# A change to a kernel

A Trainium2 kernel in Tile. Each change is traced through the code before it is run; then its result is given, and at the end why.

## The inputs

From the reference program:

~~~python
kernel_name = 'mk_adaln_d1_jaxref_r4_ba4b26'
_drawn_inputs = setup_inputs
def setup_inputs(seed: int=0):
    np.random.seed(seed)
    _w = jnp.asarray
    def _L0_attn_setup():
        import jax, jax.numpy as jnp
        import numpy as np
        NUM_HEADS = 16
        key = jax.random.key(seed)
        k1, k2, k3, k4 = jax.random.split(key, 4)
        B, N, D = (4, 512, 256)
        inputs = jax.random.normal(k1, (B, N, D), dtype=jnp.float32)
        w_in = jax.random.normal(k2, (3 * D, D), dtype=jnp.float32) * D ** (-0.5)
        w_out = jax.random.normal(k3, (D, D), dtype=jnp.float32) * D ** (-0.5)
        b_out = jax.random.normal(k4, (D,), dtype=jnp.float32) * 0.02
        return {'inputs': inputs, 'w_in': w_in, 'w_out': w_out, 'b_out': b_out}
    _L0_attn_in = _L0_attn_setup()
    def _L0_ffn_setup():
        import jax, jax.numpy as jnp
        import numpy as np
        DIM = 256
        def _reference_tuple_inner(x, W_r, W_k, W_v, mu_r, mu_k):
            B, T, C = x.shape
            x_prev = jnp.concatenate([jnp.zeros((B, 1, C), x.dtype), x[:, :-1, :]], axis=1)
            xr = mu_r * x + (1.0 - mu_r) * x_prev
            xk = mu_k * x + (1.0 - mu_k) * x_prev
            r = jax.nn.sigmoid(jnp.einsum('btc,dc->btd', xr, W_r))
            k = jnp.einsum('btc,dc->btd', xk, W_k)
            k_act = jnp.square(jax.nn.relu(k))
            out = r * jnp.einsum('btc,dc->btd', k_act, W_v)
            new_state = x[:, -1, :]
            return (out, new_state)
        key = jax.random.key(seed)
        ks = jax.random.split(key, 6)
        B, T, C = (8, 512, DIM)
        x = jax.random.normal(ks[0], (B, T, C), dtype=jnp.float32)
        s = 1.0 / np.sqrt(C)
        W_r = jax.random.uniform(ks[1], (C, C), jnp.float32, -s, s)
        W_k = jax.random.uniform(ks[2], (C, C), jnp.float32, -s, s)
        W_v = jax.random.uniform(ks[3], (C, C), jnp.float32, -s, s)
        mu_r = jax.random.uniform(ks[4], (C,), jnp.float32)
        mu_k = jax.random.uniform(ks[5], (C,), jnp.float32)
        return {'x': x, 'W_r': W_r, 'W_k': W_k, 'W_v': W_v, 'mu_r': mu_r, 'mu_k': mu_k}
    _L0_ffn_in = _L0_ffn_setup()
    _L0_c = _w((lambda *s: np.random.randn(*s).astype(np.float32) * 0.05)(8, 256))
    _L0_wmod = _w((lambda *s: np.random.randn(*s).astype(np.float32) * 0.05)(256, 6 * 256) * 256 ** (-0.5))
    _d = {'L0_attn_inputs': _L0_attn_in['inputs'], 'L0_attn_w_in': _L0_attn_in['w_in'], 'L0_attn_w_out': _L0_attn_in['w_out'], 'L0_attn_b_out': _L0_attn_in['b_out'], 'L0_ffn_W_r': _L0_ffn_in['W_r'], 'L0_ffn_W_k': _L0_ffn_in['W_k'], 'L0_ffn_W_v': _L0_ffn_in['W_v'], 'L0_ffn_mu_r': _L0_ffn_in['mu_r'], 'L0_ffn_mu_k': _L0_ffn_in['mu_k'], 'L0_c': _L0_c, 'L0_wmod': _L0_wmod}
    _x0 = _d['L0_attn_inputs']
    _d['L0_attn_inputs'] = jax.random.normal(jax.random.fold_in(jax.random.key(seed), 1), (8, 1024, 256), dtype=_x0.dtype)
    del _x0
    return _d
def setup_inputs(seed=0):
    import zlib
    import numpy as np
    out = dict(_drawn_inputs(seed))
    spreads = {}
    factors = {'L0_attn_b_out': 25.454,
     'L0_ffn_W_r': 8.0,
     'L0_ffn_W_k': 3.02,
     'L0_ffn_W_v': 2.769,
     'L0_ffn_mu_r': 8.0,
     'L0_ffn_mu_k': 5.006}
    for name, (base, spread) in spreads.items():
        noise = np.random.default_rng([zlib.crc32(name.encode()), seed]).standard_normal(out[name].shape)
        drawn = base * np.exp(spread * noise) if base else spread * noise
        out[name] = jnp.asarray(drawn.astype(out[name].dtype))
    for name, factor in factors.items():
        out[name] = (out[name] * factor).astype(out[name].dtype)
    return out
~~~

## The kernel

This version passes the check below. Lines that stand in the diff are not repeated here, as marked.

~~~python
from contextlib import ExitStack
import concourse.bass as bass
import concourse.tile as tile
from concourse import mybir
from concourse.masks import make_identity
from concourse._compat import with_exitstack
F32 = mybir.dt.float32
AF = mybir.ActivationFunctionType
ALU = mybir.AluOpType
AX = mybir.AxisListType
PSUM = bass.MemoryType.PSUM
P = 128
B, N, D = 8, 1024, 256
H, HD = 16, 16
DC = D // P
CW = 512
NC = N // CW
NT = CW // P
HG = 4
NG = H // HG
ST = 32
SP = 8
EPS = 1e-5
SCALE = HD**-0.5
MASKED = -1e30
VW = H * (HD + 1) + ST - HD - 1
KEPT = 6
DIAGONAL = [(0,), (1,), (2, 3)]
STEPS = (
    [(0, i, True) for i in DIAGONAL]
    + [(1, (i,), False) for i in range(NT)]
    + [(1, i, True) for i in DIAGONAL]
)
FIRST, WHOLE, LAST = range(3), range(3, 7), range(7, 10)
LAG = len(STEPS)
GROUP_ENDS = {2: (0, 1, 2), 4: (3, 4), 6: (5, 6), 9: (7, 8, 9)}
@with_exitstack
def adaln_block(
    ctx: ExitStack,
    tc: tile.TileContext,
    x: bass.AP,
    wqk: bass.AP,
    wv: bass.AP,
    wo: bass.AP,
    b_out: bass.AP,
    w_r: bass.AP,
    w_k: bass.AP,
    w_v: bass.AP,
    mu_r: bass.AP,
    mu_k: bass.AP,
    cT: bass.AP,
    wmod: bass.AP,
    out: bass.AP,
):
    nc = tc.nc
    const = ctx.enter_context(tc.tile_pool(name="const", bufs=1))
    sb = ctx.enter_context(tc.tile_pool(name="sb", bufs=1))
    dram = ctx.enter_context(tc.tile_pool(name="dram", bufs=1, space=bass.MemoryType.DRAM))
    ps_t = ctx.enter_context(tc.tile_pool(name="ps_t", bufs=4, space=PSUM))
# ... lines 60 to 80 stand in the diff
    def tokens(ap, b, c):
# ... lines 82 to 99 stand in the diff
    for c in range(DC):
# ... lines 101 to 118 stand in the diff
    wo_sb = load(wo, D, "wo_sb")
    wr_sb = load(w_r, D, "wr_sb")
    wk_sb = load(w_k, D, "wk_sb")
# ... lines 122 to 189 stand in the diff
                start=(c == 0),
                stop=(c == DC - 1),
# ... lines 192 to 211 stand in the diff
        def __call__(self):
            self.f()
    def both(*fs):
        def f():
            for g in fs:
                g()
        return f
    def halves(f):
        return [Item(lambda: f(0)), Item(lambda: f(1))]
    def statistics(xt, S, tag, half):
        if half == 0:
            S["st"] = sb.tile([P, NT, 6], F32, tag="st", bufs=2, name=f"st{tag}")
            S["mv"] = sb.tile([P, NT, 2], F32, tag="mv", bufs=2, name=f"mv{tag}")
# ... lines 225 to 240 stand in the diff
                S["rs"][:, t : t + 1],
                ALU.subtract,
                ALU.mult,
            )
# ... lines 245 to 254 stand in the diff
            bias=modT[:, shift, d, b : b + 1],
            scale=modT[:, scale, d, b : b + 1],
        )
# ... lines 258 to 264 stand in the diff
                    start=(d == 0),
                    stop=(d == DC - 1),
                )
    def prep(b, c):
        S = A[b, c]
        def stats(half):
            statistics(S["xa"], S, f"a{b}_{c}", half)
        def norm(half):
            normalise(S["xa"], S, f"a{b}_{c}", half)
            if half == 0:
# ... lines 275 to 281 stand in the diff
            transposed(S["h"], S["hT"][:, d, :], b, d, SHIFT_A, SCALE_A, f"pta{b}_{c}_{d}")
        def qk(n, half):
# ... lines 284 to 290 stand in the diff
                    start=(d == 0),
                    stop=(d == DC - 1),
# ... lines 293 to 321 stand in the diff
                pv.rearrange("p (t h e) -> p t h e", t=2, e=HD),
            )
        return [
            *halves(stats),
            *halves(norm),
            Item(both(lambda: turn(0), lambda: turn(1)), 1),
            Item(both(lambda: qk(0, 0), lambda: qk(1, 0)), 1),
            Item(both(lambda: v(0), lambda: v(2)), 1),
            Item(both(lambda: qk(0, 1), lambda: qk(1, 1)), 1),
        ]
    def maxima(u, k, half):
        c, tiles, diagonal = STEPS[k]
        V = U[u]
        q, kk = q_of[u % KEPT], k_of[u % KEPT]
        if ("max", c) not in V:
            V["max", c] = sb.tile(
                [P, c + 1, HG * NT], F32, tag=f"max{c}", bufs=2, name=f"max{u}_{c}"
            )
        mx = V["max", c][:, 0 if diagonal else 1]
        js = (2 * half, 2 * half + 1)
        pp = ps_s.tile([P, 2, CW], F32, tag="s", name=f"pp{u}_{k}_{half}")
        parts, at = [], 0
        for i in tiles:
            t = NT - 1 - i if diagonal else i
            n = (t + 1) * P if diagonal else CW
            parts.append((t, slice(at, at + n)))
            at += n
        def products(m):
            if m >= len(parts):
                return
            t, cols = parts[m]
            q0 = c * CW + t * P
# ... lines 354 to 360 stand in the diff
                    start=True,
                    stop=True,
                )
        def largest():
            if diagonal:
# ... lines 366 to 391 stand in the diff
        for i in tiles:
            lo = i * P if diagonal else 0
            parts.append((c * NT + i if diagonal else i, lo, slice(at, at + CW - lo)))
            at += CW - lo
        return parts, at
    def weights(u, k, half):
        c, _, diagonal = STEPS[k]
        V = U[u]
        q, kk = q_of[u % KEPT], k_of[u % KEPT]
        js = (2 * half, 2 * half + 1)
        pw = [ps_t.tile([P, CW], F32, tag="t", name=f"pw{u}_{k}_{j}") for j in js]
        parts, total = parts_of(k)
        def products(m):
            if m >= len(parts):
                return
# ... lines 407 to 413 stand in the diff
                    start=True,
                    stop=True,
                )
# ... lines 417 to 427 stand in the diff
                    compare_op=ALU.is_ge,
                    fill=0.0,
                    base=0,
                    channel_multiplier=-1,
                )
            V["w", k, half] = w
        return products, exponentials
    def attend(u, k):
        c = STEPS[k][0]
        V = U[u]
        b, g = divmod(u, NG)
        po = bank(f"po{u}_{k}")
        parts = [(at, *part) for at in GROUP_ENDS[k] for part in parts_of(at)[0]]
# ... lines 441 to 447 stand in the diff
                    start=m == 0,
                    stop=m == len(parts) - 1,
# ... lines 450 to 458 stand in the diff
        S = A[b, c]
# ... lines 460 to 508 stand in the diff
            normalise(S["x"], S, f"b{b}_{c}", half)
        def turn(d):
# ... lines 511 to 534 stand in the diff
                    S["h2T"][:, d, :CW],
                    ALU.mult,
                    ALU.add,
                )
        def receptance(t0):
# ... lines 540 to 551 stand in the diff
                    start=(d == 0),
                    stop=(d == DC - 1),
                )
# ... lines 555 to 570 stand in the diff
            Item(bias),
            Item(both(lambda: project(0), lambda: project(2)), 1),
            *halves(stats),
            *halves(norm),
            Item(lambda: turn(0), 1),
            Item(lambda: turn(1), 1),
            Item(mix),
            Item(lambda: mixed(0)),
            Item(lambda: mixed(1)),
            Item(both(lambda: receptance(0), lambda: receptance(2)), 1),
            Item(both(lambda: key(0), lambda: key(1)), 1),
            Item(both(lambda: value(0), lambda: value(2)), 1),
        ]
# ... lines 584 to 589 stand in the diff
                parts.append((half, weights(*T, half)))
            if S:
                parts.append((half, maxima(*S, half if alone else 1 - half)))
        for half in range(1 if alone else 2):
            some = [p for at, p in parts if alone or at == half]
            for m in range(2):
                for products, _ in some:
                    products(m)
            for _, after in some:
                after()
        while soon and soon[0][0] <= now:
            soon.pop(0)[1]()
        for f in fill:
            f()
        if T1 and T1[1] in GROUP_ENDS:
            finish(T1, now)
        if S:
# ... lines 607 to 613 stand in the diff
        attend(u, k)
        c = STEPS[k][0]
        if k == ends[u, c][-1]:
# ... lines 617 to 625 stand in the diff
        done = [0] * len(lists)
        for at, slot in enumerate(slots):
            taken = (at - 1) % len(STEPS) in GROUP_ENDS
            lag = [len(a) * (at + 1) / n - d for (a, n), d in zip(lists, done)]
            for n in sorted(range(len(lists)), key=lambda n: -lag[n]):
                items, over = lists[n]
                if done[n] == len(items) or lag[n] <= -1:
                    continue
                f, late = items[done[n]], lag[n] > 2.5 or at >= over - 1
                if f.pe and taken and not late:
                    continue
                if not f.pe and lag[n] <= 0:
                    continue
                taken = taken or f.pe
                slot.append(f)
                done[n] += 1
        for (items, _), d in zip(lists, done):
            slots[-1] += items[d:]
        return slots
    n_fill = NG * len(STEPS)
    units = [(u, k) for u in range(B * NG) for k in range(len(STEPS))]
    order_s, order_t = list(units), list(units)
    y, z = B * NG - 2, B * NG - 1
    order_s[-2 * LAG :] = [
        *[(y, k) for k in (*FIRST, *WHOLE)],
        *[(z, k) for k in FIRST],
        *[(y, k) for k in LAST],
        *[(z, k) for k in (*LAST, *WHOLE)],
    ]
    order_t[-2 * LAG :] = [
        *[(y, k) for k in FIRST],
        *[(z, k) for k in FIRST],
        *[(y, k) for k in (*WHOLE, *LAST)],
        *[(z, k) for k in (*WHOLE, *LAST)],
    ]
    ends = {}
    for u, k in order_t:
        ends.setdefault((u, STEPS[k][0]), []).append(k)
    slots = [[] for _ in range(len(units) + LAG)]
    def fill(items, first, last):
# ... lines 666 to 675 stand in the diff
        before = []
        if b < B - 1:
            two = prep(b + 1, 0), prep(b + 1, 1)
            before = [*two[0][:-1], *two[1][:-1], two[0][-1], two[1][-1]]
        if b < B - 1:
            some = spread([(after, n_fill - 1), (before, n_fill - LAG - 1)])
            for n, fs in enumerate(some):
                slots[at + n] += fs
        else:
# ... lines 685 to 692 stand in the diff
        compare_op=ALU.is_ge,
        fill=MASKED,
# ... lines 695 to 703 stand in the diff
        f()
    modulation(0)
# ... lines 706 to 716 stand in the diff
            order_t[now - LAG - 1] if now > LAG else None,
            order_s[now] if now < len(order_s) else None,
            now,
# ... lines 720 to 727 stand in the diff
    L0_attn_inputs,
    L0_attn_w_in,
    L0_attn_w_out,
    L0_attn_b_out,
    L0_ffn_W_r,
    L0_ffn_W_k,
    L0_ffn_W_v,
    L0_ffn_mu_r,
    L0_ffn_mu_k,
    L0_c,
    L0_wmod,
):
    import numpy as np
    import concourse.bacc as bacc
    from concourse.bass_utils import run_bass_kernel_spmd
    w_in = np.asarray(L0_attn_w_in)
    qk = np.zeros((2, H, ST, D), w_in.dtype)
    qk[:, :, :HD] = w_in[: 2 * D].reshape(2, H, HD, D)
    given = {
        "x": L0_attn_inputs,
        "wqk": qk.reshape(2 * H * ST, D).T,
        "wv": w_in[2 * D :].T,
        "wo": np.asarray(L0_attn_w_out).T,
        "b_out": L0_attn_b_out,
        "w_r": np.asarray(L0_ffn_W_r).T,
        "w_k": np.asarray(L0_ffn_W_k).T,
        "w_v": np.asarray(L0_ffn_W_v).T,
        "mu_r": L0_ffn_mu_r,
        "mu_k": L0_ffn_mu_k,
        "cT": np.asarray(L0_c).T,
        "wmod": L0_wmod,
    }
    nc = bacc.Bacc("TRN2", target_bir_lowering=False, num_devices=1)
    arrays, args = {}, []
    for name, a in given.items():
        a = np.ascontiguousarray(a)
        arrays[f"in_{name}"] = a
        args.append(
            nc.dram_tensor(
                f"in_{name}", a.shape, mybir.dt.from_np(a.dtype), kind="ExternalInput"
            ).ap()
        )
    args.append(nc.dram_tensor("out_0", (B, N, D), F32, kind="ExternalOutput").ap())
    with tile.TileContext(nc) as tc:
        adaln_block(tc, *args)
    r = run_bass_kernel_spmd(nc, [arrays], core_ids=[0])
    return r.results[0]["out_0"]
~~~

## The check

Each version is built for the chip and then run in the instruction-level simulator with its race detector on. The run must end, and the outputs must be finite and agree with the reference within bounds. A version can fail by a data race, a semaphore race, a deadlock, NaN or inf, wrong values, a read of memory that it has not written, or a refusal by the build. The simulator fills memory that was never written with NaN and refuses most reads of bytes that still belong to an earlier tile. Tile gives a tile its slot at its first write; tiles of one tag take their slots in the order in which the code first writes them, while other ready work may be reordered; a deadlock over slots is found when the kernel is built.

## Change 1, to the kernel above

~~~diff
--- before.py
+++ after.py
@@ -60,21 +60,43 @@
     ps_s = ctx.enter_context(tc.tile_pool(name="ps_s", bufs=2, space=PSUM))
     def bank(name):
         return ps_t.tile([P, CW], F32, tag="t", name=name)
-    issued = []
-    def in_order(f):
-        def g(*args, **kwargs):
-            i = f(*args, **kwargs).ins
-            if issued:
-                tc.add_manual_dep(
-                    i,
-                    issued[-1].name,
-                    mybir.DependencyInfo(
-                        mybir.DependencyClass.NoSync, mybir.DependencyReason.DATA
-                    ),
-                    reason="in order",
-                )
-            issued[:] = [i]
-        return g
+    issued = {}
+    strict = [False]
+    class InOrder:
+        def __init__(self, engine, always=False):
+            self.engine, self.always = engine, always
+        def __getattr__(self, name):
+            f = getattr(self.engine, name)
+            def g(*args, **kwargs):
+                made = f(*args, **kwargs)
+                if self.always or strict[0]:
+                    before = issued.get(id(self))
+                    if before:
+                        tc.add_manual_dep(
+                            made.ins,
+                            before.name,
+                            mybir.DependencyInfo(
+                                mybir.DependencyClass.NoSync, mybir.DependencyReason.DATA
+                            ),
+                            reason="in order",
+                        )
+                    issued[id(self)] = made.ins
+                return made
+            return g
+    pe, dve, act = InOrder(nc.tensor, True), InOrder(nc.vector), InOrder(nc.scalar)
+    pool, sync = InOrder(nc.gpsimd), InOrder(nc.sync)
+    clock = [-1]
+    due = []
+    def later(f):
+        if strict[0]:
+            due.append((clock[0] + 1, f))
+        else:
+            f()
+    def transfers():
+        some = [f for at, f in due if at <= clock[0]]
+        due[:] = [d for d in due if d[0] > clock[0]]
+        for f in some:
+            f()
     A = {(b, c): {} for b in range(B) for c in range(NC)}
     G = [dict() for _ in range(B)]
     U = [dict() for _ in range(B * NG)]
@@ -82,18 +104,18 @@
         return ap[b, c * CW : (c + 1) * CW, :].rearrange("(t p) d -> p t d", p=P)
     def load_xa(b, c):
         A[b, c]["xa"] = sb.tile([P, NT, D], F32, tag="xa", name=f"xa{b}_{c}")
-        nc.sync.dma_start(A[b, c]["xa"], tokens(x, b, c))
+        sync.dma_start(A[b, c]["xa"], tokens(x, b, c))
     load_xa(0, 0)
     def load(ap, cols, name):
         t = const.tile([P, DC, cols], F32, tag=name, name=name)
-        nc.sync.dma_start(t, ap.rearrange("(c p) e -> p c e", p=P))
+        sync.dma_start(t, ap.rearrange("(c p) e -> p c e", p=P))
         return t
     scT = load(cT, B, "scT")
     wm = []
     for n, k in enumerate((0, 1, 3, 4)):
         wm.append(sb.tile([P, DC, D], F32, tag="w", bufs=8, name=f"wm{n}"))
         if n < 2:
-            nc.sync.dma_start(
+            sync.dma_start(
                 wm[n], wmod[:, k * D : (k + 1) * D].rearrange("(c p) e -> p c e", p=P)
             )
     padded = []
@@ -101,18 +123,18 @@
         padded.append(
             sb.tile([P, 2 * H, ST], F32, tag=("step", "mix")[c], name=f"padded{c}")
         )
-        nc.sync.dma_start(
+        sync.dma_start(
             padded[c], wqk[c * P : (c + 1) * P, :].rearrange("p (h e) -> p h e", e=ST)
         )
     for n, k in ((2, 3), (3, 4)):
-        nc.sync.dma_start(
+        sync.dma_start(
             wm[n], wmod[:, k * D : (k + 1) * D].rearrange("(c p) e -> p c e", p=P)
         )
     wqk_sb = const.tile([P, DC, 2 * D], F32, tag="wqk_sb", name="wqk_sb")
     wv_sb = load(wv, D, "wv_sb")
     wgate = const.tile([P, DC, 2, D], F32, tag="wgate", name="wgate")
     for n, k in enumerate((2, 5)):
-        nc.sync.dma_start(
+        sync.dma_start(
             wgate[:, :, n, :],
             wmod[:, k * D : (k + 1) * D].rearrange("(c p) e -> p c e", p=P),
         )
@@ -122,68 +144,77 @@
     wfv_sb = load(w_v, D, "wfv_sb")
     mus = const.tile([P, 2, DC], F32, tag="mus", name="mus")
     for n, mu in enumerate((mu_r, mu_k)):
-        nc.sync.dma_start(mus[:, n, :], mu.rearrange("(c p) -> p c", p=P))
+        sync.dma_start(mus[:, n, :], mu.rearrange("(c p) -> p c", p=P))
     b_bc = const.tile([P, D], F32, tag="b_bc", name="b_bc")
-    nc.sync.dma_start(b_bc, b_out.partition_broadcast(P))
+    sync.dma_start(b_bc, b_out.partition_broadcast(P))
     ident = const.tile([P, P], F32, tag="ident", name="ident")
     make_identity(nc, ident)
     m_half = const.tile([P, NT], F32, tag="m_half", name="m_half")
-    nc.gpsimd.memset(m_half, -0.5)
+    pool.memset(m_half, -0.5)
     q_of, k_of = [], []
     for u in range(KEPT):
         q_of.append(const.tile([P, N], F32, tag=f"q{u}", name=f"q{u}"))
         k_of.append(const.tile([P, N], F32, tag=f"k{u}", name=f"k{u}"))
     zero = const.tile([P, 1], F32, tag="zero", name="zero")
     one = const.tile([P, 1], F32, tag="one", name="one")
-    nc.gpsimd.memset(zero, 0.0)
-    nc.gpsimd.memset(one, 1.0)
+    pool.memset(zero, 0.0)
+    pool.memset(one, 1.0)
     def clear_strips(u, engine=None):
         if engine is None:
-            nc.scalar.copy(q_of[u], zero.to_broadcast([P, N]))
-            nc.scalar.copy(k_of[u], one.to_broadcast([P, N]))
+            act.copy(q_of[u], zero.to_broadcast([P, N]))
+            act.copy(k_of[u], one.to_broadcast([P, N]))
         else:
             engine.memset(q_of[u], 0.0)
             engine.memset(k_of[u], 1.0)
-    zeros = const.tile([HG, P], F32, tag="zeros", name="zeros")
     v_of = []
     for n in range(2 * NC):
         v_of.append(const.tile([P, NT, VW], F32, tag=f"v{n}", name=f"v{n}"))
+    padded_of = [
+        [dram.tile([2 * HG, ST, CW], F32, tag=f"pad{n}{m}", name=f"pad{n}{m}") for m in range(2)]
+        for n in range(2)
+    ]
+    def clear_dram():
+        for n, of in enumerate((q_of[2], k_of[2])):
+            for m in range(2):
+                sync.dma_start(padded_of[n][m][:, HD:, :], of[:, :CW])
     def clear_v(n):
         to = v_of[n].rearrange("p t e -> p (t e)")
-        nc.scalar.copy(to, one.to_broadcast([P, NT * VW]))
+        act.copy(to, one.to_broadcast([P, NT * VW]))
+    def strips(t):
+        return t.rearrange("(j s) n -> j s n", s=ST)
     def row_of(t):
-        return t.rearrange("(j s) n -> j s n", s=ST)[:, HD, :]
+        return strips(t)[:, HD, :]
     def v_tile(b, i):
         return v_of[(b * NC + i // NT) % (2 * NC)][:, i % NT]
     modT = const.tile([P, 4, DC, B], F32, tag="modT", name="modT")
     sg = const.tile([P, DC, B], F32, tag="sg", name="sg")
-    nc.scalar.activation(sg, scT, AF.Tanh, scale=0.5)
-    nc.vector.tensor_scalar(sg, sg, 1.0, 0.5, ALU.add, ALU.mult)
-    nc.vector.tensor_mul(scT, scT, sg)
+    act.activation(sg, scT, AF.Tanh, scale=0.5)
+    dve.tensor_scalar(sg, sg, 1.0, 0.5, ALU.add, ALU.mult)
+    dve.tensor_mul(scT, scT, sg)
     def modulation(n0):
         pm = bank(f"pm{n0}")
         for n in (n0, n0 + 1):
             for f in range(DC):
                 at = ((n - n0) * DC + f) * B
                 for c in range(DC):
-                    in_order(nc.tensor.matmul)(
+                    pe.matmul(
                         pm[:, at : at + B],
                         wm[n][:, c, f * P : (f + 1) * P],
                         scT[:, c, :],
                         start=(c == 0),
                         stop=(c == DC - 1),
                     )
-        nc.vector.tensor_copy(
+        dve.tensor_copy(
             modT[:, n0 : n0 + 2].rearrange("p k f b -> p (k f b)"), pm[:, : 2 * DC * B]
         )
-        nc.vector.tensor_scalar_add(modT[:, n0 + 1], modT[:, n0 + 1], 1.0)
+        dve.tensor_scalar_add(modT[:, n0 + 1], modT[:, n0 + 1], 1.0)
     SHIFT_A, SCALE_A, SHIFT_B, SCALE_B = range(4)
     def gates(b):
         scb = sb.tile([P, DC, P], F32, tag="over", bufs=2, name=f"scb{b}")
-        nc.gpsimd.tensor_copy(scb, scT[:, :, b : b + 1].to_broadcast([P, DC, P]))
+        pool.tensor_copy(scb, scT[:, :, b : b + 1].to_broadcast([P, DC, P]))
         pg = bank(f"pg{b}")
         for c in range(DC):
-            in_order(nc.tensor.matmul)(
+            pe.matmul(
                 pg,
                 scb[:, c, :],
                 wgate[:, c].rearrange("p n e -> p (n e)"),
@@ -192,20 +223,20 @@
             )
         both = sb.tile([P, 2, 2 * D], F32, tag="h", bufs=2, name=f"gates{b}")
         sign, gate = both[:, 0, :], both[:, 1, :]
-        nc.vector.tensor_scalar(sign, pg, 0.0, 2.0, ALU.is_ge, ALU.mult)
-        nc.scalar.activation(gate, pg, AF.Abs)
-        nc.gpsimd.tensor_scalar_max(gate, gate, 0.25)
-        nc.vector.scalar_tensor_tensor(gate, sign, -1.0, gate, ALU.add, ALU.mult)
-        nc.vector.tensor_scalar_mul(gate[:, D:], gate[:, D:], 0.5)
+        dve.tensor_scalar(sign, pg, 0.0, 2.0, ALU.is_ge, ALU.mult)
+        act.activation(gate, pg, AF.Abs)
+        pool.tensor_scalar_max(gate, gate, 0.25)
+        dve.scalar_tensor_tensor(gate, sign, -1.0, gate, ALU.add, ALU.mult)
+        dve.tensor_scalar_mul(gate[:, D:], gate[:, D:], 0.5)
         G[b]["wo"] = sb.tile([P, DC, D], F32, tag="wob", bufs=2, name=f"wob{b}")
         G[b]["wv"] = sb.tile([P, DC, D], F32, tag="wvb", bufs=2, name=f"wvb{b}")
         G[b]["bias"] = sb.tile([P, D], F32, tag="biasb", bufs=2, name=f"biasb{b}")
         for n, (to, of) in enumerate(((G[b]["wo"], wo_sb), (G[b]["wv"], wfv_sb))):
             for c in range(DC):
-                nc.gpsimd.tensor_mul(
+                pool.tensor_mul(
                     to[:, c, :], of[:, c, :], gate[:, n * D : (n + 1) * D]
                 )
-        nc.gpsimd.tensor_mul(G[b]["bias"], b_bc, gate[:, :D])
+        pool.tensor_mul(G[b]["bias"], b_bc, gate[:, :D])
     class Item:
         def __init__(self, f, pe=0):
             self.f, self.pe = f, pe
@@ -225,16 +256,16 @@
             S["rs"] = sb.tile([P, NT], F32, tag="rs", bufs=2, name=f"rs{tag}")
         st, mv, rs = S["st"], S["mv"], S["rs"]
         for t in (2 * half, 2 * half + 1):
-            nc.vector.bn_stats(st[:, t, :], xt[:, t, :])
-            nc.vector.bn_aggr(mv[:, t, :], st[:, t, :])
+            dve.bn_stats(st[:, t, :], xt[:, t, :])
+            dve.bn_aggr(mv[:, t, :], st[:, t, :])
         if half:
-            nc.vector.tensor_scalar_add(rs, mv[:, :, 1], EPS)
-            nc.gpsimd.tensor_tensor(rs, rs, m_half, ALU.pow)
+            dve.tensor_scalar_add(rs, mv[:, :, 1], EPS)
+            pool.tensor_tensor(rs, rs, m_half, ALU.pow)
     def normalise(xt, S, tag, half):
         if half == 0:
             S["h"] = sb.tile([P, NT, D], F32, tag="h", bufs=2, name=f"h{tag}")
         for t in (2 * half, 2 * half + 1):
-            nc.vector.tensor_scalar(
+            dve.tensor_scalar(
                 S["h"][:, t, :],
                 xt[:, t, :],
                 S["mv"][:, t, 0:1],
@@ -245,10 +276,10 @@
     def transposed(h, to, b, d, shift, scale, name):
         pt = bank(name)
         for t in range(NT):
-            in_order(nc.tensor.transpose)(
+            pe.transpose(
                 pt[:, t * P : (t + 1) * P], h[:, t, d * P : (d + 1) * P], ident
             )
-        nc.scalar.activation(
+        act.activation(
             to,
             pt,
             AF.Identity,
@@ -258,7 +289,7 @@
     def rows(to, lhs, rhs, ts):
         for n, t in enumerate(ts):
             for d in range(DC):
-                in_order(nc.tensor.matmul)(
+                pe.matmul(
                     to[:, n * D : (n + 1) * D],
                     lhs[:, d, t * P : (t + 1) * P],
                     rhs[:, d, :],
@@ -275,7 +306,7 @@
                 return
             nxt = b * NC + c + 1
             if nxt < B * NC:
-                load_xa(nxt // NC, nxt % NC)
+                later(lambda: load_xa(nxt // NC, nxt % NC))
         def turn(d):
             if d == 0:
                 S["hT"] = sb.tile([P, DC, CW], F32, tag="hT", bufs=2, name=f"hT{b}_{c}")
@@ -284,7 +315,7 @@
             pq = bank(f"pq{b}_{c}_{n}_{half}")
             at = n * D + half * P
             for d in range(DC):
-                in_order(nc.tensor.matmul)(
+                pe.matmul(
                     pq,
                     wqk_sb[:, d, at : at + P],
                     S["hT"][:, d, :],
@@ -293,29 +324,38 @@
                 )
             w = sb.tile([P, CW], F32, tag="qk", bufs=2, name=f"qk{b}_{c}_{n}_{half}")
             if n == 0:
-                nc.scalar.mul(w, pq, SCALE)
+                act.mul(w, pq, SCALE)
             else:
-                nc.scalar.copy(w, pq)
-            for g2 in range(2):
-                to = (q_of, k_of)[n][(b * NG + 2 * half + g2) % KEPT]
-                queue = nc.scalar if n and b == 0 else nc.sync
-                if n == 0 and b * NG + 2 * half + g2 >= KEPT:
-                    nc.sync.dma_start(
-                        row_of(to)[:, c * CW : (c + 1) * CW].rearrange(
-                            "j (t q) -> j t q", q=P
-                        ),
-                        zeros.unsqueeze(1).to_broadcast([HG, NT, P]),
-                    )
-                for j in range(HG):
-                    queue.dma_start(
-                        to[j * ST : j * ST + HD, c * CW : (c + 1) * CW],
-                        w[(g2 * HG + j) * HD : (g2 * HG + j + 1) * HD, :],
-                    )
+                act.copy(w, pq)
+            def to_strips():
+                queue = act if n else sync
+                for g2 in range(2):
+                    to = (q_of, k_of)[n][(b * NG + 2 * half + g2) % KEPT]
+                    for j in range(HG):
+                        queue.dma_start(
+                            to[j * ST : j * ST + HD, c * CW : (c + 1) * CW],
+                            w[(g2 * HG + j) * HD : (g2 * HG + j + 1) * HD, :],
+                        )
+            def by_dram():
+                scratch = padded_of[n][half]
+                sync.dma_start(scratch[:, :HD, :], w)
+                def read():
+                    for g2 in range(2):
+                        to = (q_of, k_of)[n][(b * NG + 2 * half + g2) % KEPT]
+                        sync.dma_start(
+                            to[:, c * CW : (c + 1) * CW],
+                            scratch[g2 * HG : (g2 + 1) * HG].rearrange("h s n -> (h s) n"),
+                        )
+                later(read)
+            if strict[0]:
+                later(by_dram)
+            else:
+                to_strips()
         def v(t0):
             pv = bank(f"pv{b}_{c}_{t0}")
             rows(pv, S["hT"], wv_sb, (t0, t0 + 1))
             to = v_of[(b * NC + c) % (2 * NC)]
-            nc.scalar.copy(
+            act.copy(
                 to[:, t0 : t0 + 2, : H * (HD + 1)].rearrange(
                     "p t (h e) -> p t h e", e=HD + 1
                 )[:, :, :, :HD],
@@ -354,7 +394,7 @@
             k0 = c * CW if diagonal else 0
             for n2, j in enumerate(js):
                 rs = slice(j * ST, (j + 1) * ST)
-                in_order(nc.tensor.matmul)(
+                pe.matmul(
                     pp[:, n2, cols],
                     q[rs, q0 : q0 + P],
                     kk[rs, k0 : k0 + cols.stop - cols.start],
@@ -366,26 +406,31 @@
                 blocks = len(parts)
                 lo = parts[0][1].stop - P
                 on = pp[:, :, lo : lo + blocks * P].rearrange("p h (m q) -> p h m q", q=P)
-                nc.vector.tensor_add(
+                dve.tensor_add(
                     on, on, mask.unsqueeze(1).unsqueeze(1).to_broadcast([P, 2, blocks, P])
                 )
             for t, cols in parts:
                 to = mx[:, t * HG + js[0] : t * HG + js[0] + 2]
-                nc.vector.tensor_reduce(to, pp[:, :, cols], AX.X, ALU.max)
+                dve.tensor_reduce(to, pp[:, :, cols], AX.X, ALU.max)
         return products, largest
+    def join(u, c):
+        V = U[u]
+        if c:
+            mx = V["max", c]
+            dve.tensor_max(mx[:, 0], mx[:, 0], mx[:, 1])
     def subtract(u, c):
         V = U[u]
         mx = V["max", c]
-        if c:
-            nc.vector.tensor_max(mx[:, 0], mx[:, 0], mx[:, 1])
         pt = bank(f"pmx{u}_{c}")
         for t in range(NT):
-            in_order(nc.tensor.transpose)(
+            pe.transpose(
                 pt[:HG, t * P : (t + 1) * P], mx[:, 0, t * HG : (t + 1) * HG], ident
             )
         row = sb.tile([HG, CW], F32, tag="mrow", name=f"mrow{u}_{c}")
-        nc.scalar.mul(row, pt[:HG, :], -1.0)
-        nc.sync.dma_start(row_of(q_of[u % KEPT])[:, c * CW : (c + 1) * CW], row)
+        act.mul(row, pt[:HG, :], -1.0)
+        later(
+            lambda: sync.dma_start(row_of(q_of[u % KEPT])[:, c * CW : (c + 1) * CW], row)
+        )
     def parts_of(k):
         c, tiles, diagonal = STEPS[k]
         parts, at = [], 0
@@ -407,7 +452,7 @@
             kt, lo, cols = parts[m]
             for n2, j in enumerate(js):
                 rs = slice(j * ST, (j + 1) * ST)
-                in_order(nc.tensor.matmul)(
+                pe.matmul(
                     pw[n2][:, cols],
                     kk[rs, kt * P : (kt + 1) * P],
                     q[rs, c * CW + lo : (c + 1) * CW],
@@ -417,11 +462,11 @@
         def exponentials():
             w = sb.tile([P, 2, CW], F32, tag="w", bufs=8, name=f"w{u}_{k}_{half}")
             for n2 in range(2):
-                nc.scalar.activation(w[:, n2, :total], pw[n2][:, :total], AF.Exp)
+                act.activation(w[:, n2, :total], pw[n2][:, :total], AF.Exp)
             if diagonal:
                 blocks = len(parts)
                 on = w.rearrange("p h (m q) -> p h m q", q=CW // 2)[:, :, :blocks, :P]
-                nc.gpsimd.affine_select(
+                pool.affine_select(
                     out=on,
                     in_=on,
                     pattern=[[0, 2], [0, blocks], [1, P]],
@@ -441,7 +486,7 @@
         ws = {(at, half): V.pop(("w", at, half)) for at in GROUP_ENDS[k] for half in range(2)}
         for m, (at, kt, lo, cols) in enumerate(parts):
             for j in range(HG):
-                in_order(nc.tensor.matmul)(
+                pe.matmul(
                     po[j * ST : (j + 1) * ST, lo:],
                     v_tile(b, kt)[:, (g * HG + j) * (HD + 1) :][:, :ST],
                     ws[at, j // 2][:, j % 2, cols],
@@ -450,9 +495,9 @@
                 )
         if ("o", c) not in V:
             V["o", c] = sb.tile([P, CW], F32, tag="o", bufs=3, name=f"o{u}_{c}")
-            nc.scalar.copy(V["o", c], po)
+            act.copy(V["o", c], po)
         else:
-            nc.vector.tensor_add(V["o", c], V["o", c], po)
+            dve.tensor_add(V["o", c], V["o", c], po)
     def gather(u, c):
         V = U[u]
         b, g = divmod(u, NG)
@@ -460,49 +505,50 @@
         if g == 0:
             S["oT"] = sb.tile([P, DC, CW], F32, tag=f"oT{c}", bufs=2, name=f"oT{b}_{c}")
         if g % 2 == 0:
-            S["sums"] = dram.tile([2 * HG, CW], F32, tag="sums", bufs=4, name=f"sums{u}_{c}")
-        nc.sync.dma_start(
-            S["sums"][(g % 2) * HG : (g % 2 + 1) * HG, :], row_of(V["o", c])
-        )
-        for j in range(HG):
-            at = (g % 2) * HG * HD + j * HD
-            nc.sync.dma_start(
-                S["oT"][at : at + HD, g // 2, :], V["o", c][j * ST : j * ST + HD, :]
-            )
+            S["od"] = dram.tile([2 * HG, ST, CW], F32, tag="od", bufs=4, name=f"od{u}_{c}")
+        od = S["od"][(g % 2) * HG : (g % 2 + 1) * HG]
+        sync.dma_start(od.rearrange("h s n -> (h s) n"), V["o", c])
+        at = (g % 2) * HG * HD
+        later(
+            lambda: sync.dma_start(S["oT"][at : at + HG * HD, g // 2, :], od[:, :HD, :])
+        )
     def spread_sums(b, c, d):
         S = A[b, c]
         S["few", d] = sb.tile([2 * HG * SP, CW // SP], F32, tag="few", bufs=2, name=f"few{b}_{c}_{d}")
-        nc.sync.dma_start(S["few", d], S["sums"].rearrange("h (s q) -> (h s) q", s=SP))
+        sync.dma_start(S["few", d], S["od"][:, HD, :].rearrange("h (s q) -> h s q", s=SP))
     def invert(b, c, d):
+        few = A[b, c]["few", d]
+        dve.reciprocal(few, few)
+    def write_over(b, c, d):
         S = A[b, c]
-        few = S["few", d]
-        nc.vector.reciprocal(few, few)
         over = dram.tile([2 * HG, CW], F32, tag="over", bufs=4, name=f"over{b}_{c}_{d}")
-        nc.sync.dma_start(over.rearrange("h (s q) -> (h s) q", s=SP), few)
+        sync.dma_start(over.rearrange("h (s q) -> (h s) q", s=SP), S["few", d])
+        S["overs", d] = over
+    def read_over(b, c, d):
+        S = A[b, c]
         S["over", d] = sb.tile([P, CW], F32, tag="over", bufs=2, name=f"ov{b}_{c}_{d}")
-        for h in range(2 * HG):
-            nc.sync.dma_start(
-                S["over", d][h * HD : (h + 1) * HD, :],
-                over[h, :].partition_broadcast(HD),
-            )
+        sync.dma_start(
+            S["over", d],
+            S["overs", d].unsqueeze(1).to_broadcast([2 * HG, HD, CW]),
+        )
     def divide(b, c, d):
         S = A[b, c]
-        nc.gpsimd.tensor_mul(S["oT"][:, d, :], S["oT"][:, d, :], S["over", d])
+        pool.tensor_mul(S["oT"][:, d, :], S["oT"][:, d, :], S["over", d])
     def post(b, c):
         S = A[b, c]
         before = {}
         def load_xb():
             S["x"] = sb.tile([P, NT, D], F32, tag="xb", bufs=2, name=f"xb{b}_{c}")
-            nc.sync.dma_start(S["x"], tokens(x, b, c))
+            sync.dma_start(S["x"], tokens(x, b, c))
         def bias():
             for t in range(NT):
-                nc.gpsimd.tensor_add(S["x"][:, t, :], S["x"][:, t, :], G[b]["bias"])
+                pool.tensor_add(S["x"][:, t, :], S["x"][:, t, :], G[b]["bias"])
         def flat(t0):
             return S["x"][:, t0 : t0 + 2, :].rearrange("p t e -> p (t e)")
         def project(t0):
             py = bank(f"py{b}_{c}_{t0}")
             rows(py, S["oT"], G[b]["wo"], (t0, t0 + 1))
-            nc.vector.tensor_add(flat(t0), flat(t0), py)
+            dve.tensor_add(flat(t0), flat(t0), py)
         def stats(half):
             statistics(S["x"], S, f"b{b}_{c}", half)
         def norm(half):
@@ -511,24 +557,24 @@
             if d == 0:
                 S["h2T"] = sb.tile([P, DC, CW + 1], F32, tag="h2T", name=f"h2T{b}_{c}")
                 if c == 0:
-                    nc.gpsimd.memset(S["h2T"][:, :, 0:1], 0.0)
+                    pool.memset(S["h2T"][:, :, 0:1], 0.0)
                 else:
-                    nc.gpsimd.tensor_copy(S["h2T"][:, :, 0:1], A[b, 0]["edge"])
+                    pool.tensor_copy(S["h2T"][:, :, 0:1], A[b, 0]["edge"])
             to = S["h2T"][:, d, 1:]
             transposed(S["h"], to, b, d, SHIFT_B, SCALE_B, f"ptb{b}_{c}_{d}")
         def mix():
             if c == 0:
                 S["edge"] = sb.tile([P, DC, 1], F32, tag="edge", name=f"edge{b}")
-                nc.gpsimd.tensor_copy(S["edge"], S["h2T"][:, :, CW:])
+                pool.tensor_copy(S["edge"], S["h2T"][:, :, CW:])
             S["step"] = sb.tile([P, DC, CW], F32, tag="step", name=f"step{b}_{c}")
             S["mix"] = sb.tile([P, DC, CW], F32, tag="mix", name=f"mix{b}_{c}")
             for d in range(DC):
-                nc.gpsimd.tensor_sub(
+                pool.tensor_sub(
                     S["step"][:, d, :], S["h2T"][:, d, 1:], S["h2T"][:, d, :CW]
                 )
         def mixed(n):
             for d in range(DC):
-                nc.vector.scalar_tensor_tensor(
+                dve.scalar_tensor_tensor(
                     (S["mix"], S["step"])[n][:, d, :],
                     S["step"][:, d, :],
                     mus[:, n, d : d + 1],
@@ -540,12 +586,12 @@
             pr = bank(f"pr{b}_{c}_{t0}")
             rows(pr, S["mix"], wr_sb, (t0, t0 + 1))
             r = sb.tile([P, CW], F32, tag="r", bufs=2, name=f"r{b}_{c}_{t0}")
-            nc.scalar.activation(r, pr, AF.Tanh, scale=0.5)
+            act.activation(r, pr, AF.Tanh, scale=0.5)
             S["r", t0] = r
         def key(e):
             pk = bank(f"pk{b}_{c}_{e}")
             for d in range(DC):
-                in_order(nc.tensor.matmul)(
+                pe.matmul(
                     pk,
                     wk_sb[:, d, e * P : (e + 1) * P],
                     S["step"][:, d, :],
@@ -555,16 +601,16 @@
             if e == 0:
                 S["ka"] = sb.tile([P, DC, CW], F32, tag="mix", name=f"ka{b}_{c}")
             ka = S["ka"][:, e, :]
-            nc.scalar.activation(ka, pk, AF.Relu)
-            nc.gpsimd.tensor_mul(ka, ka, ka)
+            act.activation(ka, pk, AF.Relu)
+            pool.tensor_mul(ka, ka, ka)
         def value(t0):
             pv = bank(f"pkv{b}_{c}_{t0}")
             rows(pv, S["ka"], G[b]["wv"], (t0, t0 + 1))
             r = S["r", t0]
-            nc.vector.scalar_tensor_tensor(r, r, 1.0, pv, ALU.add, ALU.mult)
-            nc.gpsimd.tensor_add(flat(t0), flat(t0), r)
+            dve.scalar_tensor_tensor(r, r, 1.0, pv, ALU.add, ALU.mult)
+            pool.tensor_add(flat(t0), flat(t0), r)
             if t0:
-                nc.sync.dma_start(tokens(out, b, c), S["x"])
+                later(lambda: sync.dma_start(tokens(out, b, c), S["x"]))
         return [
             Item(load_xb),
             *([Item(lambda: gates(b), 1)] if c == 0 else []),
@@ -584,6 +630,8 @@
     soon = []
     def step(T, T1, S, now, fill):
         alone = not (T and S)
+        clock[0] = now
+        transfers()
         parts = []
         for half in range(2):
             if T:
@@ -607,7 +655,8 @@
             u, c = S[0], STEPS[S[1]][0]
             left[u, c] = left.get((u, c), sum(c == other for other, _, _ in STEPS)) - 1
             if left[u, c] == 0:
-                soon.append((now + 2, lambda: subtract(u, c)))
+                join(u, c)
+                soon.append((now + 1, lambda: subtract(u, c)))
         soon.sort(key=lambda z: z[0])
     def finish(T, now):
         u, k = T
@@ -617,9 +666,9 @@
             soon.append((now + 1, lambda: gather(u, c)))
             b, g = divmod(u, NG)
             if g % 2:
-                soon.append((now + 2, lambda: spread_sums(b, c, g // 2)))
-                soon.append((now + 3, lambda: invert(b, c, g // 2)))
-                soon.append((now + 5, lambda: divide(b, c, g // 2)))
+                for n, f in enumerate((spread_sums, invert, write_over, read_over)):
+                    soon.append((now + 2 + n, lambda f=f: f(b, c, g // 2)))
+                soon.append((now + 7, lambda: divide(b, c, g // 2)))
     left = {}
     def spread(lists):
         slots = [[] for _ in range(n_fill)]
@@ -666,10 +715,8 @@
         for n, f in enumerate(items):
             slots[first + n * (last - first) // len(items)].append(f)
     first, second = prep(0, 0), prep(0, 1)
-    fill([lambda: clear_strips(2), lambda: clear_strips(3)], 0, 1)
     fill([*first[6:], *second[6:], lambda: modulation(2)], 0, LAG)
-    fill([lambda u=u: clear_strips(u) for u in range(NG, KEPT)], 2, 6)
-    fill([lambda: clear_v(2), lambda: clear_v(3)], 6, LAG)
+    fill([lambda: clear_v(2), lambda: clear_v(3)], 2, LAG)
     for b in range(B):
         at = LAG + b * n_fill
         after = post(b - 1, 0) + post(b - 1, 1) if b else []
@@ -685,8 +732,8 @@
             fill(after, at, at + n_fill - LAG + 2)
             fill(post(b, 0), at + n_fill - LAG + 3, at + n_fill)
     mask = const.tile([P, P], F32, tag="mask", name="mask")
-    nc.gpsimd.memset(mask, 0.0)
-    nc.gpsimd.affine_select(
+    pool.memset(mask, 0.0)
+    pool.affine_select(
         out=mask,
         in_=mask,
         pattern=[[-1, P]],
@@ -695,9 +742,10 @@
         base=0,
         channel_multiplier=1,
     )
-    nc.gpsimd.memset(zeros, 0.0)
-    clear_strips(0, nc.vector)
-    clear_strips(1, nc.gpsimd)
+    clear_strips(0, dve)
+    clear_strips(1, pool)
+    clear_strips(2)
+    clear_dram()
     for n in range(2):
         clear_v(n)
     for f in first[:2]:
@@ -706,11 +754,12 @@
     for f in first[2:4]:
         f()
     for c in range(DC):
-        nc.scalar.copy(
+        act.copy(
             wqk_sb[:, c, :].rearrange("p (h e) -> p h e", e=HD), padded[c][:, :, :HD]
         )
     for f in first[4:6] + second[:6]:
         f()
+    strict[0] = True
     for now, f in enumerate(slots):
         step(
             order_t[now - LAG] if now >= LAG else None,
@@ -720,8 +769,12 @@
             f,
         )
     finish(order_t[-1], len(slots))
-    for _, f in soon:
-        f()
+    while soon or due:
+        clock[0] += 1
+        transfers()
+        while soon and soon[0][0] <= clock[0]:
+            soon.pop(0)[1]()
+    strict[0] = False
     for f in post(B - 1, 1):
         f()
 def kernel(
~~~

### Trace

1. Hunks in order.
 - The `in_order` wrapper becomes the class `InOrder`. `pe` is always chained; `dve`, `act`, `pool` and `sync` are chained while `strict[0]` holds. `clock`, `due`, `later` and `transfers` are new.
 - Loads and clears are renamed to the wrappers. The `zeros` tile goes. Four DRAM tiles `pad{n}{m}` of [8, 32, 512] come, filled by `clear_dram`. `strips` is a helper.
 - `norm` defers `load_xa`. `qk` uses `to_strips` before strict mode and `by_dram` in it. The q row zeroing goes.
 - `subtract` loses the max join, which becomes `join`; its row DMA is deferred. `gather` writes the DRAM tile `od` and defers the read into `oT`. `invert` is split into `write_over` and `read_over`.
 - The output DMA is deferred. `soon` times change: subtract +1, divide +7. `clear_strips` is called for 0, 1 and 2 only. A drain loop ends the steps.

2. Ordering edges: can the chain close a cycle? `before = issued.get(id(self))` is always an instruction emitted earlier, and each wrapper has its own key. Data edges also point backwards. So only a slot can close a cycle: a tile whose first write is emitted before the last access of the tile whose slot it needs. Every deferred access must be tested for that (steps 5 and 6).

3. Padding rows: `clear_strips` no longer runs for 3, 4 and 5. Who writes rows 16..31 of those strips? The items of `prep` are stats, stats, norm, norm, turn, qk half 0, v, qk half 1. Before strict mode `first[4:6] + second[:6]` runs qk half 0 only, which touches units 0 and 1, and those are cleared by `dve` and `pool`. Half 1 gives units 2 and 3 in slots 2 and 6 (five items over LAG = 10 land in 0, 2, 4, 6, 8). Those go through `by_dram`, which reads all 128 rows into `to[:, c * CW : (c + 1) * CW]` for c = 0 and 1.
 `clear_dram` fills `[:, HD:, :]`, 8 x 16 x 512 elements, from 128 x 512 of `q_of[2]` (0) and `k_of[2]` (1), which `clear_strips(2)` wrote just before. `scratch[:, :HD, :]` gets the other rows. Every byte has a writer.

4. The removed zeroing of row 16 of q for units >= 6: is the old negative maximum still there when `maxima` runs? Unit 6 reuses strip 0, and `by_dram` copies the scratch, whose q row 16 is 0 and is never overwritten, since later writes stop at HD. The k scratch keeps 1. The row is zero again before the unit's products.

5. `qk` slots, bufs=2: one item makes two `w` tiles, and their readers are emitted one clock later. Two qk items in one slot would make the third `act.mul` precede the first tile's DMA. `spread` takes at most one item per list per slot; the leftover line only matters if the list is unfinished at slot 39, and `late` from slot 28 finishes it earlier. The initial slots are distinct. `transfers()` runs at the start of the next step, before its fill. No cycle there.
 Scratch reuse: half 1 of c = 0 and of c = 1 are adjacent items 14 and 15. Item at s: write at s+1, read at s+2. Item at s+1: write at s+2. In `due` the read was appended during `transfers` of s+1, the second `by_dram` in the fill after it. So the read is emitted first and the write follows as a tracked overwrite.

6. Other slots with deferral.
 - `mrow`, one slot: subtracts are at least three steps apart (u's c = 1 ends at 10u+9, the next c = 0 at 10u+12), and the DMA follows one step later. In the tail z c = 0 ends at X+9 and y c = 1 at X+12.
 - `xa`, one slot: the next load follows the last `normalise`. Is `A[b, c]["xa"]` set before stats? Norm is index 3 and the next stats index 7 of `before`, with one item per slot; set in time.
 - `xb`, two slots: the third load comes a whole `post` after the first output DMA.
 - `w`, eight slots: three steps give 6 and the next step 2 before `attend` pops them; exactly 8, unchanged.
 - `over`, two slots: read_over to divide spans two steps, and `gates` comes at 40b+10 after the divide of that step. Free.
 - `few`, `o`, `oT`: the next tiles that need their slots are many steps away.

7. Strip reads arriving before use: items of `before` for b+1 sit in slots 40b+10 onward, 16 items over 29. Item 12 (half 0, c = 1) runs at 40b+37 at the latest by the lag rule, and its read comes at 40b+39. Unit 4b+4 starts at 40b+40. Items 14 and 15 serve units that start at 40b+60.
 The other way: unit 4b+7 overwrites strip (4b+1) % 6, whose weights end at 40b+29. Item 14 needs 16(at+1)/29 - 14 > -1, so at >= 23, now >= 40b+33. The old data is spent.

8. Row of maxima: c = 1 ends at 10u+9, subtract at 10u+10, DMA at the start of 10u+11. Weights for c = 1 start at 10u+13. c = 0 is far earlier. Tail: z c = 0 row at X+11 against X+13; y c = 1 at X+14 against X+16; z c = 1 at X+21 against X+23. `join` is emitted after the last `largest` of its c.

9. Division chain: finish at n, `od` write n+1, `oT` read n+2, `few` n+2, reciprocal n+3, write n+4, read n+5, multiply n+7. `od[:, :HD, :]` of 4 x 16 x 512 fills `oT[at : at + 64]`, at = 0 or 64. `few` takes row 16 of eight heads, 8 x 8 x 64 into 64 x 64. `overs` repeats each head 16 times; a source may repeat in a DMA. The DMA page's rule that SBUF partitions come from dim 0 alone (the Trainium skill, DMA rules) is met: every SBUF side is a plain [P, n] slice, and the splits are on the DRAM side. The Trainium skill does not say whether the builder accepts sides of unequal rank; the element counts agree.
 Is `post` late enough? (b-1, 0): the divide is at 40b+10, and `soon` runs before the fill that starts there. (b-1, 1): 40b+17, while its project comes near 40b+32. Tail (7, 0): z k = 2 is index 305 of `order_t`, finish at 316, divide 323; `post(7, 0)` starts in slot 323, after `soon`.

10. Drain: `finish(order_t[-1], 330)` appends ascending times, and `soon` is otherwise empty (y's gather went at 324). The loop advances `clock`, runs `due`, including the output DMA of (7, 0), then divide at 337. `post(7, 1)` runs with strict off, so `later` calls at once. Late lambdas bind per-call locals, and `f=f` fixes the loop one.

11. DMA through DRAM: completion order is not issue order on one queue, as the DMA page warns. The chain edges are NoSync, but the write and read of `pad`, `od` and `over` touch tracked tiles, so a semaphore wait is generated for each.

12. Weighing: no slot cycle, no unwritten row and no late read was found. The riskiest access is the full-strip read from `padded_of`, closed by `clear_dram` and by the order in `due`. What remains open is builder acceptance of unequal ranks and of `made.ins` on every wrapped call. The forecast is a pass.

Verdict before the run: it passes the check (chance of passing: 84 in 100).

### Result

The version passed the check. It also gave the right result on a Trainium2 chip.

## Why change 1 passed

A near version read memory that it had not written, or went out of bounds:

~~~text
RuntimeError: Attempt to read data for sbuf tensor oT7_1_13257 (id: 1221) accessed memory that's potentially conflicting with
  - oT5_1_9718 (line 501, id: 903)
~~~

From that version to this one:

~~~diff
--- before.py
+++ after.py
@@ -93,4 +93,9 @@
         else:
             f()
+    def transfers():
+        some = [f for at, f in due if at <= clock[0]]
+        due[:] = [d for d in due if d[0] > clock[0]]
+        for f in some:
+            f()
     A = {(b, c): {} for b in range(B) for c in range(NC)}
     G = [dict() for _ in range(B)]
@@ -627,7 +632,5 @@
         alone = not (T and S)
         clock[0] = now
-        for f in [f for at, f in due if at <= now]:
-            f()
-        due[:] = [d for d in due if d[0] > now]
+        transfers()
         parts = []
         for half in range(2):
@@ -767,9 +770,10 @@
         )
     finish(order_t[-1], len(slots))
-    for _, f in soon:
-        f()
+    while soon or due:
+        clock[0] += 1
+        transfers()
+        while soon and soon[0][0] <= clock[0]:
+            soon.pop(0)[1]()
     strict[0] = False
-    for _, f in due:
-        f()
     for f in post(B - 1, 1):
         f()
~~~

The place most easily broken is the drain after the last step. `finish(order_t[-1], len(slots))` queues `gather` at 331, the four sum functions at 332 to 335 and `divide` at 337. `gather` does not read back into `oT` itself; it puts that DMA in `due` for 332. `while soon or due:` advances `clock[0]` by one and calls `transfers()` before the `soon` entries, so the DMA into `S["oT"][at : at + HG * HD, g // 2, :]` is issued at 332, before `divide` at 337.

The near version emptied all of `soon` with `for _, f in soon:` and only then ran `for _, f in due:`. There `divide` was issued before the last `oT` DMA. For unit 31 (b = 7, g = 3) that leaves rows 64 to 127 of plane d = 1 unwritten. Tag `oT1` has two slots, so `oT7_1` follows `oT5_1`, the exact pair in the message. The reader is not named; it is likely the `pool.tensor_mul` in `divide`.

The deciding rule comes from the code and the message: a dependency is only drawn on accesses already emitted, so a deferred write must be emitted before its reader; the simulator refuses most reads of bytes that still belong to an earlier tile.

The trace in hindsight. The forecast was right. Step 9 laid out the times (`oT` read n+2, multiply n+7), and step 10 followed the drain, where "The loop advances `clock`, runs `due`" is what the near version lacked. Neither step asked what happens if `soon` empties before `due`, and step 12 named `padded_of` as the riskiest access instead. One detail of step 6 is false: `load_xb` is the first item of `post` and `spread` takes one item per list per slot, so `gates` comes at 40b+11 and not at 40b+10. It still follows the divide at 40b+10, so the conclusion about `over` stands. The pass settles the doubts about builder acceptance: unequal ranks in the DMAs and `made.ins` on the wrapped calls were accepted.

To carry over. When a change splits an operation into two deferred queues, check the tail that flushes them: each deferred write must still be emitted before every reader held in the other queue, by clock and not queue by queue.
